# A change to a kernel

A Trainium2 kernel in raw Bass. Each change is traced through the code before it is run; then its result is given, and at the end why.

## The inputs

From the reference program:

~~~python
kernel_name = 'mk_flamingo_gated_d2_seqx_r4_f5c8e8'
~~~

The reference program's inputs, by name, type and shape:

~~~text
x: float32 [4, 512, 256]
ctx_1024: float32 [4, 512, 256]
mask_BxS2_bk1: bool [4, 512]
mask_SxS2_fk1: float32 [512, 512]
g_xattn: float32 [2]
g_ffn: float32 [2]
L0_xattn_relative_bias: float32 [1, 16, 512, 512]
L0_xattn_Wq: float32 [256, 256]
L0_xattn_bq: float32 [256]
L0_xattn_Wk: float32 [256, 256]
L0_xattn_bk: float32 [256]
L0_xattn_Wv: float32 [256, 256]
L0_xattn_bv: float32 [256]
L0_xattn_Wo: float32 [256, 256]
L0_xattn_bo: float32 [256]
L0_ffn_Wp1: float32 [256, 128]
L0_ffn_bp1: float32 [128]
L0_ffn_Wp2: float32 [128, 8]
L0_ffn_bp2: float32 [8]
L0_ffn_W1: float32 [8, 256, 512]
L0_ffn_b1: float32 [8, 512]
L0_ffn_W2: float32 [8, 512, 256]
L0_ffn_b2: float32 [8, 256]
L0_ffn_Wo: float32 [256, 256]
L0_ffn_bo: float32 [256]
L1_xattn_Wq: float32 [256, 256]
L1_xattn_bq: float32 [256]
L1_xattn_Wk: float32 [256, 256]
L1_xattn_bk: float32 [256]
L1_xattn_Wv: float32 [256, 256]
L1_xattn_bv: float32 [256]
L1_xattn_Wo: float32 [256, 256]
L1_xattn_bo: float32 [256]
L1_ffn_gate_w: float32 [8, 256]
L1_ffn_experts_gate_up: float32 [8, 704, 256]
L1_ffn_experts_down: float32 [8, 256, 352]
L1_ffn_shared_gate_w: float32 [704, 256]
L1_ffn_shared_up_w: float32 [704, 256]
L1_ffn_shared_down_w: float32 [256, 704]
L1_ffn_shared_expert_gate_w: float32 [1, 256]
~~~

## The kernel

This version passes the check below. Parts that the changes do not touch are left out, as marked.

~~~python
from contextlib import ExitStack
import concourse.bass as bass
from concourse import mybir
ALU = mybir.AluOpType
ACT = mybir.ActivationFunctionType
F32 = mybir.dt.float32
F32R = mybir.dt.float32r
U32 = mybir.dt.uint32
U8 = mybir.dt.uint8
I32 = mybir.dt.int32
P = 128
HP = P // 2
B, S, D = 4, 512, 256
H, DH = 16, 16
N = B * S
DC = D // P
TT = N // P
# ... lines 18 to 21 left out
HG = 4
# ... lines 23 to 31 left out
PARTS = 8
# ... lines 33 to 48 left out
def load_context(eng, w, a, ld, b):
    eng.dma_start(w.cT[:, :, b * S:(b + 1) * S],
                  a["ctxT"].rearrange("(c p) n -> p c n", p=P)[:, :, b * S:(b + 1) * S]).then_inc(ld.ctx[b], 16)
def load_rest(eng, sb, w, a, ld):
    L = "L0_xattn_"
# ... lines 54 to 65 left out
    eng.dma_start(w.bv[:, :], a[L + "bv"].partition_broadcast(P)).then_inc(ld.v, 16)
# ... lines 67 to 70 left out
def load_bias(eng, at, bias_dram, hg, j):
    slot = (hg * HG + j) % BIAS_SLOTS
    src = bias_dram.rearrange("h (p t) k -> h p t k", p=P)
    eng.dma_start(at.bias[slot], src[hg * HG + j]).then_inc(at.bias_loaded[slot], 16)
def load_operand(eng, at, dram, per_head_bias, which, hg, b, batches=1):
    dst = at.ks if which else at.qs
    parts = dram.qk[which].rearrange("(g j h) d s n -> g h d s j n", j=HG // 2, h=2)
    for row, part, times in RUNS[which]:
        row += 1 if per_head_bias and row == KS else 0
        for half in range(2):
            src = parts[hg, half, :, :, :, b * S:(b + batches) * S]
            if part is None:
# ... lines 83 to 85 left out
            for i in range(times):
                first = half * HP + row + i
                rows = slice(first, first + (2 * DH if part is None else (DH - 1) * times + 1), times)
                eng.dma_start(dst[rows, :, b % 2:b % 2 + batches, :].rearrange("p j b t -> p j (b t)").bitcast(F32),
                              src.bitcast(F32)).then_inc(at.qk_loaded[b % 2], 16)
def load_keymask(eng, at, dram, b, batches=1):
    src = dram.keymask[b:b + batches, :].rearrange("b t -> (b t)").unsqueeze(0).unsqueeze(1)
    for half in range(2):
        eng.dma_start(at.ks[half * HP + KS:half * HP + KS + 1, :, b % 2:b % 2 + batches, :].rearrange(
            "p j b t -> p j (b t)").bitcast(F32), src.to_broadcast([1, HG // 2, batches * S]).bitcast(F32)
                      ).then_inc(at.qk_loaded[b % 2], 16)
def load_qk(eng, at, dram, per_head_bias, hg, b):
    for which in range(2):
        load_operand(eng, at, dram, per_head_bias, which, hg, b)
    if per_head_bias:
        load_keymask(eng, at, dram, b)
def projection_phase(nc, sem, sb, w, at, a, dram, ld, tag):
    mask_kept, mask_stored = sem(tag + "mask_kept"), sem(tag + "mask_stored")
    consts, gates_ready, q_scaled = sem(tag + "consts"), sem(tag + "gates_ready"), sem(tag + "q_scaled")
    stats_done, mv_done, var_ready = sem(tag + "stats_done"), sem(tag + "mv_done"), sem(tag + "var_ready")
# ... lines 106 to 122 stand in the diff
    def part(n, i):
        return sb.parts[:, home[n // 2], i, n % 2, :]
    def store(eng, g, i):
        which, mo, b = place(2 * g)
        rows = dram.qk[which, mo * H // 2:(mo + 1) * H // 2, :, i, b * S:(b + 2) * S].rearrange("h d n -> (h d) n")
        eng.dma_start(rows.bitcast(F32), sb.parts[:, home[g], i, :, :].rearrange("p b t -> p (b t)").bitcast(F32)
                      ).then_inc(stored[g], 16)
# ... lines 130 to 139 stand in the diff
            load_rest(sp, sb, w, a, ld)
            sp.wait_ge(mask_kept, 1)
            sp.dma_start(dram.keymask.bitcast(F32), w.mf[:, :].bitcast(F32)).then_inc(mask_stored, 16)
            store_low(sp, 0)
            store_low(sp, 1)
            load_bias(sp, at, a["bias"], 0, 0)
            sp.wait_ge(mask_stored, 16)
            load_keymask(sp, at, dram, 0, 2)
            sp.wait_ge(stored[0], 32)
            load_operand(sp, at, dram, True, 1, 0, 0, 2)
            for j in range(1, HG - 1):
                load_bias(sp, at, a["bias"], 0, j)
            sp.wait_ge(consts, 3)
            store_low(sp, 4)
            sp.wait_ge(stored[4], 32)
            load_operand(sp, at, dram, True, 0, 0, 0, 2)
            store_low(sp, 5)
            load_bias(sp, at, a["bias"], 0, HG - 1)
            store_low(sp, KEY_LATE[0])
            sp.wait_ge(ld.o, 32)
        @block.gpsimd
        def _(pool):
# ... lines 162 to 173 left out
            nc.gpsimd.memset(at.vq[:, :, :, :, DH:DH + 1], 1.0).then_inc(consts, 1)
# ... lines 175 to 193 stand in the diff
                for c in range(DC):
# ... lines 195 to 201 left out
            def project(n):
                which, mo, b = place(n)
                if which == 0:
                    pe.wait_ge(xT_kept, b + 1)
# ... lines 206 to 209 left out
                src = w.cT if which else sb.xT
# ... lines 211 to 223 left out
            turn(2)
# ... lines 225 to 232 stand in the diff
            act.dma_start(w.bqk[:, 1, :], a["L0_xattn_bk"]).then_inc(ld.bk, 16)
# ... lines 234 to 237 left out
            def head(n):
                which, mo, b = place(n)
                act.wait_ge(proj_done, n + 1)
                if n == 2 * LAST:
# ... lines 242 to 250 stand in the diff
                nc.scalar.activation(sb.std[:, rows], sb.rstd[:, rows], ACT.Sqrt).then_inc(std_ready, 1)
            def keep_x(g):
                act.wait_ge(turned, g + 1)
                nc.scalar.activation(sb.xT[:, :, g * S:(g + 1) * S],
                                     sb.ps[:, 4 + 2 * (g % 2):6 + 2 * (g % 2), :], ACT.Copy).then_inc(xT_kept, 1)
            act.wait_ge(ld.bk, 16)
# ... lines 257 to 263 stand in the diff
            for n in range(5, NK):
                head(n)
            keep_x(0)
# ... lines 267 to 284 stand in the diff
        @block.vector
        def _(dve):
            def cut_parts(n):
                which, mo, b = place(n)
                dve.wait_ge(head_done, n + 1)
                if n == 2 * LAST:
# ... lines 291 to 301 stand in the diff
                    nc.vector.bn_stats(sb.stats[:, t, :], sb.x[:, t, :]).then_inc(stats_done, 1)
            def variance(i):
# ... lines 304 to 308 left out
                nc.vector.tensor_scalar(sb.rstd[:, rows], sb.mv[:, rows, 1], EPS, None, ALU.add).then_inc(var_ready, 1)
# ... lines 310 to 341 left out
            normalise(2)
# ... lines 343 to 355 stand in the diff
    qk_loaded, bias_loaded = at.qk_loaded, at.bias_loaded
# ... lines 357 to 364 left out
    out_kept = sem(tag + "out_kept")
# ... lines 366 to 371 stand in the diff
        for hg in range(GROUPS):
# ... lines 373 to 386 left out
    for n in range(HEADS):
        act_upto[n] = sum(len(act_tiles(i)) for i in range(n + 1))
# ... lines 389 to 402 left out
    for n in range(HEADS):
        ring_tiles(between(n)[0])
        if n % HG == 0 and n >= 2 * HG:
            ring_out()
# ... lines 407 to 412 stand in the diff
        return AHEAD + 4 * n + (2 if n else 0)
    def slot(b, j):
        return j + HG * (b % 2) if j < HG - 1 else j
    with nc.Block() as block:
        @block.sync
        def _(sp):
            def zero_slots(hg):
                sp.wait_ge(at.zeros_ready, 2)
                rows = slice(hg * SLOT_TILES // GROUPS, (hg + 1) * SLOT_TILES // GROUPS)
                dst = dram.xs.rearrange("(r p) d -> p r d", p=P)[:, rows, :]
                sp.dma_start(dst[:, :, 0:D], sb.zeros[:, :].unsqueeze(1).to_broadcast([P, SLOT_TILES // GROUPS, D])
                             ).then_inc(zeroed, 16)
                sp.dma_start(dst[:, :, D:DW], sb.spare[:, rows, :].bitcast(F32)).then_inc(zeroed, 16)
            def next_bias(hg, j):
# ... lines 427 to 429 left out
                load_bias(sp, at, bias_dram, hg + 1, j)
            if at.store_late is not None:
                at.store_late(sp)
            def body(hg, first, last):
                for b in range(at.loaded_ahead if first else 1, B):
                    sp.wait_ge(scores_done, (hg * 4 + b) * 16 + 16)
                    for stored in at.stored_early if first and b == 2 else ():
                        sp.wait_ge(*stored)
                    load_qk(sp, at, dram, per_head_bias, hg, b)
                    if per_head_bias and b == 1 and not (first or last):
                        next_bias(hg, 0)
# ... lines 441 to 446 stand in the diff
                if not last:
                    sp.wait_ge(scores_done, (hg * 4 + 4) * 16 + 16)
                    load_qk(sp, at, dram, per_head_bias, hg + 1, 0)
# ... lines 450 to 453 left out
        def _(pe):
            pe.nop().then_inc(scores_done, 32)
            def scores(u):
                for n, k in order[u:u + 2]:
                    hg, b, j = n // M, n % M // HG, n % HG
                    place = tile_place[at_order[n, k]]
                    loads = hg * 2 + b // 2 + 1 - (b % 2 if at.joint_load else 0)
# ... lines 461 to 464 left out
                    rows = slice(j % 2 * HP, j % 2 * HP + KEPT)
# ... lines 466 to 472 stand in the diff
                    if kt % 2 == 0:
# ... lines 474 to 482 left out
            def values(hg, b, kt):
                if kt == 0:
                    pe.wait_ge(exp_first, hg * B + b + 1)
# ... lines 486 to 491 stand in the diff
                    pair = at.pT[:, slot(b, j), kt // 2 * 2:kt // 2 * 2 + 2, :].rearrange(
# ... lines 493 to 497 left out
            def turn_out(hg, b):
# ... lines 499 to 503 left out
                                               sb.ident[:, :])
# ... lines 505 to 510 stand in the diff
                    u = tiles_issued(hg * M + m)
                    if not (first and b == 0):
                        values(*before(hg, b), j)
                    early, late = between(hg * M + m)
                    for i in range(0, early, 2) if u < len(order) else ():
# ... lines 516 to 524 stand in the diff
                        values(hg, B - 1, kt)
                    turn_out(hg, B - 1)
            groups(pe, body)
        @block.vector
        def _(dve):
            dve.nop().then_inc(biased, 2)
            dve.nop().then_inc(out_done, 1)
            def add_bias(u):
                n, k = order[u]
                hg, b, j = n // M, n % M // HG, n % HG
                bias = hg * HG + j if per_head_bias else 0
                if per_head_bias and b == 0 and k == 0:
                    dve.wait_ge(bias_loaded[bias % BIAS_SLOTS], (bias // BIAS_SLOTS + 1) * 16)
# ... lines 538 to 540 left out
                nc.vector.tensor_tensor_reduce(
                    at.s[n % 4][:, k, :], sb.ps[:, ring_bank(tile_place[u]), :], at.bias[bias % BIAS_SLOTS][:, k, :],
                    -1.0, 3.0e38, ALU.add, ALU.min, at.nmax[:, n % 4, k:k + 1]).then_inc(biased, 1)
# ... lines 544 to 549 left out
            def normalise(hg, b):
                dve.wait_ge(sums_ready, hg * B + b + 1)
                dst = sb.tok[:, b * QT:(b + 1) * QT, 0:D].rearrange("p t (g f) -> p g t f", g=GROUPS)
                nc.vector.tensor_tensor(
# ... lines 554 to 561 stand in the diff
                    u = tiles_issued(hg * M + m)
                    early, late = between(hg * M + m)
                    for i in range(early) if u < len(order) else ():
                        add_bias(u + i)
                    if j == 0 and not (first and b < 2):
                        invert_sums(*before(*before(hg, b)))
# ... lines 568 to 573 stand in the diff
                    invert_sums(hg, B - 1)
                    normalise(hg, B - 1)
            groups(dve, body)
        @block.scalar
        def _(act):
# ... lines 579 to 581 left out
            def subtract_max(n):
                for k in act_tiles(n):
                    act.wait_ge(biased, at_order[n, k] + 1 + 2)
                    s = at.s[n % 4][:, k, :]
                    nc.scalar.activation(s, s, ACT.Identity, bias=at.nmax[:, n % 4, k:k + 1],
# ... lines 587 to 596 left out
                                         sb.ps[:, 2:4, cols], ACT.Exp).then_inc(done, 1)
            def keep_out(hg, b):
# ... lines 599 to 612 stand in the diff
                        subtract_max(1)
                    if j == HG - 1:
# ... lines 615 to 624 left out
        def _(pool):
# ... lines 626 to 628 left out
            def subtract_max(n, k):
                pool.wait_ge(biased, at_order[n, k] + 1 + 2)
                s = at.s[n % 4][:, k, :]
                nc.gpsimd.tensor_scalar(s, s, -1.0, at.nmax[:, n % 4, k:k + 1],
# ... lines 633 to 638 stand in the diff
                    src[:, bass.ds(hg, 1), :, :].rearrange("p g t (j d) -> p (g t) j d", j=HG)).then_inc(v_ready, 1)
            for n, k in pool_tiles(0):
                subtract_max(n, k)
            def body(hg, first, last):
# ... lines 643 to 650 left out
def output_phase(nc, sem, sb, w, tag, args, m):
# ... lines 652 to 655 left out
    norm_done, turned, xT_kept = sem(tag + "norm_done"), sem(tag + "turned"), sem(tag + "xT_kept")
# ... lines 657 to 662 left out
    with nc.Block() as block:
        @block.sync
        def _(sp):
# ... lines 666 to 668 left out
        def _(pe):
# ... lines 670 to 679 left out
            def turn_normed(g):
                pe.wait_ge(norm_done, B * (g + 1))
                if g >= 2:
                    pe.wait_ge(xT_kept, g - 1)
# ... lines 684 to 697 left out
            def gate_logits(g):
                pe.wait_ge(xT_kept, g + 1)
# ... lines 700 to 733 left out
        def _(pool):
            nc.gpsimd.memset(m.gw[:, :, E1 + 1:GW], 0.0).then_inc(gw_padded, 1)
            for g in range(QT):
                xs = tile_of(sb.x, g)
                nc.gpsimd.tensor_tensor(xs, xs, w.bo[:, :].unsqueeze(1).to_broadcast([P, B, D]),
                                        ALU.add).then_inc(bias_added, 1)
        @block.scalar
        def _(act):
# ... lines 742 to 750 left out
            def keep_normed(g):
                act.wait_ge(turned, g + 1)
                nc.scalar.activation(turned_tile_of(g), banks(g), ACT.Copy).then_inc(xT_kept, 1)
# ... lines 754 to 768 left out
        def _(dve):
            def add(g):
                dve.wait_ge(bias_added, g + 1)
                for v in range(2):
                    dve.wait_ge(proj_done, 2 * g + v + 1)
                    xs = tile_of(sb.x, g)[:, 2 * v:2 * v + 2, :]
                    nc.vector.scalar_tensor_tensor(xs, sb.ps[:, 4 + 2 * (g % 2) + v, :].rearrange("p (a d) -> p a d", a=2), w.gate, xs,
                                                   ALU.mult, ALU.add).then_inc(added, 1)
            def statistics(g):
# ... lines 778 to 785 left out
                nc.vector.tensor_scalar(sb.rstd[:, B * g:B * (g + 1)], sb.mv[:, B * g:B * (g + 1), 1], EPS, None,
                                        ALU.add).then_inc(var_ready, 1)
# ... lines 788 to 796 left out
            for g in range(QT):
                add(g)
# ... lines 799 to 802 left out
def middle_phase(nc, sem, sb, w, at, a, dram, f, ld, stored, cleared, tag):
# ... lines 804 to 813 left out
    d_done, down_kept, v_copied = sem(tag + "d_done"), sem(tag + "down_kept"), sem(tag + "v_copied")
    hid_scaled, hid_added, consts = sem(tag + "hid_scaled"), sem(tag + "hid_added"), sem(tag + "consts")
    head_done, low_done = sem(tag + "head_done"), sem(tag + "low_done")
# ... lines 817 to 822 left out
        after = [key[2 * b], key[2 * b + 1]] + (query[b - 1] if b else []) + (query[b] if b == B - 1 else [])
# ... lines 824 to 829 left out
    d_release = [(v_copied, use[1] + 1) if use[0] == "v" else (down_kept, DC * use[1] + use[2] + 1)
# ... lines 831 to 837 left out
    def part_rows(use, part):
        which, b, mo = use
        rows = dram.qk[1 if which == "k" else 0, mo * H // 2:(mo + 1) * H // 2, :, part, b * S:(b + 1) * S]
# ... lines 841 to 844 left out
    with nc.Block() as block:
        @block.sync
        def _(sp):
# ... lines 848 to 852 left out
            L = "L1_xattn_"
            sp.dma_start(w.v[:, :, :], a[L + "Wv"].rearrange("(c p) n -> p c n", p=P)).then_inc(ld.v, 16)
            sp.dma_start(w.bv[:, :], a[L + "bv"].partition_broadcast(P)).then_inc(ld.v, 16)
            for b in range(B):
                sp.dma_start(w.cT[:, :, b * S:(b + 1) * S],
# ... lines 858 to 868 left out
            def store(m):
                sp.wait_ge(low_done, m + 1)
                sp.dma_start(part_rows(cuts[m], 1), sb.parts[:, m % PARTS, 1, :].bitcast(F32)
                             ).then_inc(stored[m % PARTS], 16)
# ... lines 873 to 880 left out
            sp.dma_start(at.bias[0], a["mask"].rearrange("(p t) k -> p t k", p=P)).then_inc(ld.mask, 16)
            load_expert(2)
            for m in range(2):
                store(m)
            load_expert(3)
            for m in range(2, len(cuts)):
                for b in range(2):
                    if m == cuts.index(query[b][0]) + 4:
                        for use in (key[2 * b], query[b][0]):
                            k = cuts.index(use)
                            sp.wait_ge(stored[k % PARTS], 32 * (k // PARTS + 1))
                        load_qk(sp, at, dram, False, 0, b)
                store(m)
            sp.wait_ge(ld.o, 32)
        @block.gpsimd
        def _(pool):
            for b in range(B):
                xs = tiles_of(sb.x, b)
                nc.gpsimd.tensor_tensor(xs, xs, w.bo[:, :].unsqueeze(1).to_broadcast([P, QT, D]),
                                        ALU.add).then_inc(bias_added, 1)
# ... lines 901 to 905 left out
            nc.gpsimd.iota(sb.spare[:, :, :], pattern=[[P, SLOT_TILES], [0, DW - D]], base=2 * N,
                           channel_multiplier=1).then_inc(at.zeros_ready, 1)
            pool.wait_ge(ffn_scaled, 1)
            for v in range(TT // 2):
                pool.wait_ge(norm_done, QT * (v // 2 + 1))
                xs, hs = sb.x[:, 2 * v:2 * v + 2, :], f.gh[:, v % 2, :, :]
                nc.gpsimd.tensor_tensor(xs, xs, f.bo[:, :].unsqueeze(1).to_broadcast([P, 2, D]),
                                        ALU.add).then_inc(hid_added, 1)
# ... lines 914 to 918 left out
                nc.gpsimd.tensor_tensor(xs, xs, hs, ALU.add).then_inc(hid_added, 1)
        @block.tensor
        def _(pe):
# ... lines 922 to 979 left out
            def project(use):
# ... lines 981 to 988 left out
                src = w.cT if which == "k" else sb.xT
# ... lines 990 to 994 left out
            def values(v):
# ... lines 996 to 998 left out
                for i in range(2):
                    t = 2 * v + i
                    for c in range(DC):
                        last = nc.tensor.matmul(sb.ps[:, d_bank(("v", v)), i * D:(i + 1) * D],
                                                w.cT[:, c, t * P:(t + 1) * P], w.v[:, c, :],
# ... lines 1004 to 1065 left out
        def _(act):
# ... lines 1067 to 1074 left out
            def route_gelu(b):
                act.wait_ge(r1_done, b + 1)
                nc.scalar.activation(f.r1[:, b:b + 1], sb.ps[:, 0, 0:1], ACT.Gelu, bias=f.bp1[:, 0:1]).then_inc(r1_kept, 1)
            def gelu(b, mo):
# ... lines 1079 to 1081 left out
                nc.scalar.activation(f.h[:, b % 2, mo, :], sb.ps[:, u_bank(ups[b][mo]), :], ACT.Gelu,
                                     bias=f.b1[:, b % 2, mo:mo + 1]).then_inc(gelu_done, 1)
            def head(use):
                m = cuts.index(use)
                act.wait_ge(u_done, u_order.index(use) + 1)
                if m >= PARTS:
                    act.wait_ge(stored[m % PARTS], 32 * (m // PARTS))
                nc.scalar.activation(sb.parts[:, m % PARTS, 0, :], sb.ps[:, u_bank(use), :], ACT.Identity,
                                     bias=bias_of(use)).then_inc(head_done, 1)
                act.wait_ge(head_done, m + 1)
                act.dma_start(part_rows(use, 0), sb.parts[:, m % PARTS, 0, :].bitcast(F32)).then_inc(stored[m % PARTS], 16)
# ... lines 1093 to 1129 left out
        def _(dve):
            def add_attention(b):
                dve.wait_ge(bias_added, b + 1)
                for v in range(2):
                    dve.wait_ge(o_done, 2 * b + v + 1)
                    xs = sb.x[:, QT * b + 2 * v:QT * b + 2 * v + 2, :].rearrange("p a d -> p (a d)")
                    nc.vector.scalar_tensor_tensor(xs, sb.ps[:, 2 + v, :], w.gate, xs,
                                                   ALU.mult, ALU.add).then_inc(added, 1)
            def add_ffn(b):
                for v in range(2):
# ... lines 1140 to 1142 left out
                    nc.vector.scalar_tensor_tensor(xs, sb.ps[:, 2 + v, :], f.gate03, xs,
                                                   ALU.mult, ALU.add).then_inc(added, 1)
            def statistics(k):
# ... lines 1146 to 1154 left out
                nc.vector.tensor_scalar(sb.rstd[:, QT * b:QT * (b + 1)], sb.mv[:, QT * b:QT * (b + 1), 1], EPS, None,
                                        ALU.add).then_inc(var_ready, 1)
# ... lines 1157 to 1167 left out
            def choose(b):
                dve.wait_ge(r2_done, b + 1)
                nc.vector.tensor_tensor(f.logits[:, b, :], sb.ps[0:1, 1, 0:E0], f.bp2[:, :], ALU.add).then_inc(logits_kept, 1)
# ... lines 1171 to 1174 left out
            def keep_v(v):
                dve.wait_ge(d_done, d_order.index(("v", v)) + 1)
                nc.vector.tensor_tensor(
                    sb.v[:, 2 * v:2 * v + 2, :], sb.ps[:, d_bank(("v", v)), :].rearrange("p (a d) -> p a d", a=2),
                    w.bv[:, :].unsqueeze(1).to_broadcast([P, 2, D]), ALU.add).then_inc(v_copied, 1)
            def keep_down(b):
                for mo in range(DC):
# ... lines 1182 to 1184 left out
                    nc.vector.tensor_scalar(f.rT[:, mo, :], sb.ps[:, d_bank(("down", b, mo)), :],
                                            f.b2[:, b % 2, mo:mo + 1], None, ALU.add).then_inc(down_kept, 1)
            def cut_parts(use):
                m = cuts.index(use)
                dve.wait_ge(head_done, m + 1)
                if m >= PARTS:
                    dve.wait_ge(stored[m % PARTS], 32 * (m // PARTS))
                nc.vector.scalar_tensor_tensor(sb.parts[:, m % PARTS, 1, :], sb.ps[:, u_bank(use), :], bias_of(use),
                                               sb.parts[:, m % PARTS, 0, :], ALU.add, ALU.subtract).then_inc(low_done, 1)
# ... lines 1194 to 1248 left out
def mixture_phase(nc, sem, sb, m, args, scr, zeroed, out):
# ... lines 1250 to 1263 left out
    xT_kept = sem("xT_kept")
# ... lines 1265 to 1295 left out
    with nc.Block() as block:
        @block.sync
        def _(sp):
# ... lines 1299 to 1329 left out
        def _(pool):
# ... lines 1331 to 1351 left out
            pool.wait_ge(zeroed, 16 * 2 * (H // HG))
# ... lines 1353 to 1378 left out
            def body(it, first, last):
                for u in range(step_tiles(last)):
# ... lines 1381 to 1383 left out
                    elif not first:
# ... lines 1385 to 1389 left out
            for b in range(B):
                pool.wait_ge(y_loaded[b], 16 * 2)
                rows = slice(QT * b, QT * (b + 1))
                nc.gpsimd.tensor_tensor(m.yg[1][:, rows, :], m.yg[0][:, rows, 0:D], m.yg[1][:, rows, :],
                                        ALU.add).then_inc(y_summed, 1)
        @block.tensor
        def _(pe):
# ... lines 1397 to 1438 left out
            def turn_x(it, u):
                pe.wait_ge(xg_loaded[u % 4], (it + (u // 4 + 1)) * 16)
                pe.wait_ge(xT_kept, it * 4 + (u + 1))
# ... lines 1442 to 1445 left out
            def up(it, u, e):
                pe.wait_ge(xT_kept, it * 4 + (u + 2))
# ... lines 1448 to 1479 left out
            def body(it, first, last):
                earlier = None if first else expert_of(it - 1, 3)
                for u in range(step_tiles(last)):
                    expert = expert_of(it, u)
                    if not (first and u == 0):
# ... lines 1485 to 1488 left out
                    if not (first and u == 0):
# ... lines 1490 to 1504 left out
        def _(act):
            act.nop().then_inc(xT_kept, 1)
# ... lines 1507 to 1520 left out
            def keep_x(it, u):
                act.wait_ge(x_turned, it * 4 + (u + 1 + 4))
                act.wait_ge(up_done, it * 4 + (u + 1))
                nc.scalar.activation(m.xgT[:, u % 2, :, :].rearrange("p c s -> p (c s)"), sb.ps[:, 4, 0:D],
                                     ACT.Copy).then_inc(xT_kept, 1)
# ... lines 1526 to 1535 left out
            def body(it, first, last):
                for u in range(step_tiles(last)):
                    if not (first and u == 0):
# ... lines 1539 to 1547 left out
        def _(dve):
# ... lines 1549 to 1555 left out
            def by_expert(col):
                return col.to_broadcast([P, TT, E])
            def gating():
# ... lines 1559 to 1569 left out
                link(nc.vector.tensor_reduce(m.sum[:, :], m.e[:, :, :], mybir.AxisListType.X, ALU.add))
                link(nc.vector.reciprocal(m.rsum[:, :], m.sum[:, :]))
                link(nc.vector.tensor_tensor(m.e[:, :, :], m.e[:, :, :], by_expert(m.rsum[:, :].unsqueeze(2)), ALU.mult))
# ... lines 1573 to 1580 left out
                iota = m.count[:, 0:E].unsqueeze(1).to_broadcast([P, TT, E])
# ... lines 1582 to 1584 left out
                nc.vector.tensor_tensor(m.hot[:, 2, :, :], m.hot[:, 0, :, :], m.hot[:, 1, :, :], ALU.add).then_inc(hot_ready, 1)
                shared_product(0, 0, 1)
                for c in range(2):
                    link(nc.vector.tensor_tensor(m.sel[:, :, :], m.hot[:, c, :, :], m.e[:, :, :], ALU.mult))
                    link(nc.vector.tensor_reduce(m.w[:, c, :], m.sel[:, :, :], mybir.AxisListType.X, ALU.add))
                dve.wait_ge(shared_gate, 1)
                link(nc.vector.tensor_scalar(m.sw[:, :], m.sw[:, :], 1.0, 3.0e38, ALU.add, ALU.min))
                link(nc.vector.reciprocal(m.w[:, 2, :], m.sw[:, :]))
                link(nc.vector.tensor_scalar(m.w[:, :, :], m.w[:, :, :], m.gate, None, ALU.mult))
            def slots():
# ... lines 1595 to 1598 left out
                for e in range(E):
                    last = nc.vector.tensor_tensor_scan(m.upto[:, :, e], m.tri[:, 1, 0:TT], m.total[:, :, e], 0.0,
                                                        ALU.mult, ALU.add)
                link(last)
                link(nc.vector.tensor_scalar(m.edge[:, :], m.count[:, 0:TT], float(P), None, ALU.mult))
                link(nc.vector.tensor_tensor(m.above[:, :, :], m.upto[:, TT - 1, :].unsqueeze(2).to_broadcast([P, E, TT]),
                                             m.edge[:, :].unsqueeze(1).to_broadcast([P, E, TT]), ALU.is_gt))
                link(nc.vector.tensor_reduce(m.tiles[:, :], m.above[:, :, :], mybir.AxisListType.X, ALU.add))
                link(nc.vector.tensor_tensor_scan(m.ends[:, :], m.tri[:, 1, 0:E], m.tiles[:, :], 0.0, ALU.mult, ALU.add))
# ... lines 1608 to 1610 left out
                link(nc.vector.tensor_tensor(m.upto[:, :, :], m.upto[:, :, :], before, ALU.add))
                link(nc.vector.tensor_tensor(m.upto[:, :, :], m.upto[:, :, :],
                                             m.starts[:, :].unsqueeze(1).to_broadcast(tile), ALU.add))
                shared_product(0, 0, 2)
                for c in range(2):
                    link(nc.vector.tensor_tensor(m.sel[:, :, :], m.hot[:, c, :, :], m.upto[:, :, :], ALU.mult))
                    link(nc.vector.tensor_reduce(m.slotf[:, c, :], m.sel[:, :, :], mybir.AxisListType.X, ALU.add))
                link(nc.vector.tensor_copy(m.slot[:, :, :], m.slotf[:, :, :]))
                link(nc.vector.tensor_tensor(m.past[:, :, :], m.count[:, :].unsqueeze(2).to_broadcast([P, ST, E]),
                                             m.ends[:, :].unsqueeze(1).to_broadcast([P, ST, E]), ALU.is_ge))
                link(nc.vector.tensor_reduce(m.tile_f[:, :], m.past[:, :, :], mybir.AxisListType.X, ALU.add))
# ... lines 1622 to 1636 left out
            def shared_add(half, b):
                for q in range(QT):
                    t = b * QT + q
                    dve.wait_ge(s_down, half * TT + t + 1)
                    nc.vector.scalar_tensor_tensor(sb.x[:, t, :], sb.ps[:, down_bank(half, b, q), 0:D], m.w[:, 2, t:t + 1],
                                                   sb.x[:, t, :], ALU.mult, ALU.add).then_inc(x_added, 1)
            def expert_add(b):
# ... lines 1644 to 1646 left out
                nc.vector.tensor_tensor(sb.x[:, rows, :], sb.x[:, rows, :], m.yg[1][:, rows, :],
                                        ALU.add).then_inc(y_added, 1)
# ... lines 1649 to 1666 left out
            def body(it, first, last):
                for u in range(step_tiles(last)):
# ... lines 1669 to 1671 left out
                    elif not first:
# ... lines 1673 to 1688 left out
def build(nc, a, out):
    ctx = ExitStack()
    with ctx:
        names = [0]
        layer_sems, used = [ctx.enter_context(ExitStack())], []
        def sem(name):
            used.append(layer_sems[0].enter_context(nc.semaphore(name)))
            return used[-1]
        def buffers(stack):
            def made(name, shape, dt):
                names[0] += 1
                return stack.enter_context(nc.sbuf_tensor(f"{name}_{names[0]}", shape, dt))
            return made
        def dram(name, shape, dt):
            return nc.dram_tensor(name, shape, dt, kind="Internal").ap()
        sb, buf = Names(), buffers(ctx)
        sb.x = buf("x", [P, TT, D], F32)
        sb.tok = buf("tok", [P, TT, DW], F32)
        sb.xT = buf("xT", [P, DC, N], F32)
        sb.ident = buf("ident", [P, P], F32)
        sb.stats = buf("stats", [P, TT, 6], F32)
        sb.mv = buf("mv", [P, TT, 2], F32)
        sb.std = buf("std", [P, TT], F32)
        sb.rstd = buf("rstd", [P, TT], F32)
        sb.gates = buf("gates", [P, 4], F32)
        sb.rawg = buf("rawg", [P, 4], F32)
        sb.gate03 = buf("gate03", [P, 1], F32)
        sb.warm = buf("warm", [P, 2], F32)
        sb.zeros = buf("zeros", [P, D], F32)
        sb.spare = buf("spare", [P, SLOT_TILES, DW - D], I32)
        sb.ps = ctx.enter_context(nc.psum_tensor("ps", [P, 8, 512], F32))
        aw = Names()
        aw.o = buf("o", [P, DC, D], F32)
        aw.bo = buf("bo", [P, D], F32)
        scratch = Names()
        scratch.keymask = dram("keymask_scratch", [B, S], F32R)
        scratch.xs = dram("slots_in", [SLOT_TILES * P, DW], F32)
        scratch.ys = dram("slots_out", [2 * N + SLOT_TILES * P, D], F32)
        scratch.qk = [dram(f"qk_scratch{i}", [2, H, DH, 2, N], F32R) for i in range(2)]
        def input_loads(layer):
            ld, made = Names(), lambda name: ctx.enter_context(nc.semaphore(f"L{layer}_{name}_loaded"))
            ld.k, ld.bk, ld.v, ld.q, ld.o, ld.mask, ld.gates = [made(s) for s in ("k", "bk", "v", "q", "o", "mask", "gates")]
            ld.x, ld.ctx = [made(f"x{b}") for b in range(B)], [made(f"ctx{b}") for b in range(B)]
            return ld
        def attention_buffers(layer, at, made):
            sb.v = made("v", [P, TT, D], F32)
            bias = made("bias", [P, HG if layer == 0 else 1, QT, S], F32)
            at.bias = [bias[:, i, :, :] for i in range(HG if layer == 0 else 1)]
            at.qs = made("qs", [P, HG // 2, 2, S], F32R)
# ... lines 1738 to 1753 stand in the diff
        projection_buffers(0, buffers(pm))
        ld = input_loads(0)
        for layer in range(2):
            if layer == 0:
                at.qk_loaded = [sem(f"qk_loaded{i}") for i in range(2)]
            at.bias_loaded = [sem(f"bias_loaded{j}") for j in range(BIAS_SLOTS if layer == 0 else 0)]
            dr = Names()
            dr.qk, dr.keymask, dr.xs = scratch.qk[layer], scratch.keymask, scratch.xs
            if layer == 0:
                projection_phase(nc, sem, sb, aw, at, a, dr, ld, "p0_")
            pm.close()
            with ExitStack() as am:
# ... lines 1766 to 1772 left out
                at.oT = buf("oT", [P, S], F32)
# ... lines 1774 to 1780 stand in the diff
                attention_buffers(1, at, buffers(mem))
                projection_buffers(1, buffers(pm))
                ld = input_loads(1)
            aw.gate = sb.gates[:, layer:layer + 1]
            with ExitStack() as fm:
                if layer == 0:
# ... lines 1787 to 1807 left out
                    stored = [ctx.enter_context(nc.semaphore(f"L1_stored{i}")) for i in range(PARTS)]
# ... lines 1809 to 1811 left out
                    layer_sems[0] = ctx.enter_context(ExitStack())
# ... lines 1813 to 1819 stand in the diff
                    m.gw = buf("gw", [P, DC, GW], F32)
# ... lines 1821 to 1824 left out
                    m.sum = buf("sum", [P, TT], F32)
# ... lines 1826 to 1865 left out
                    output_phase(nc, sem, sb, aw, "o1_", a, m)
                    mixture_phase(nc, sem, sb, m, a, scratch, zeroed, out)
def load_gate(sp, m, a, router_loaded):
    sp.dma_start(m.gw[:, :, 0:E1 + 1], a["gate_w"].rearrange("(c p) e -> p c e", p=P)).then_inc(router_loaded, 16)
    for half in range(2):
# ... lines 1871 to 1877 left out
    for chunk, row, h, src, n in SHARED_ROWS[half]:
        sp.dma_start(m.sdn[row:row + n, half, chunk, :], a["down"][E1 + h, src:src + n, :]
                     ).then_inc(m.half_loaded[half], 16)
def kernel(**inputs):
# ... lines 1882 to 1891 left out
    laid = {
        "x": i["x"],
        "ctxT": i["ctx_1024"].reshape(N, D).T,
        "keymask": i["mask_BxS2_bk1"].view(_np.uint32),
        "mask": i["mask_SxS2_fk1"],
        "bias": i["L0_xattn_relative_bias"][0],
# ... lines 1898 to 1922 left out
~~~

## The check

Each version is built for the chip and then run in the instruction-level simulator with its race detector on. The run must end, and the outputs must be finite and agree with the reference within bounds. A version can fail by a data race, a semaphore race, a deadlock, NaN or inf, wrong values, a read of memory that it has not written, or a refusal by the build. The simulator fills memory that was never written with NaN and refuses most reads of bytes that still belong to an earlier tile.

## Change 1, to the kernel above

~~~diff
--- before.py
+++ after.py
@@ -106,17 +106,16 @@
     std_ready, rstd_ready = sem(tag + "std_ready"), sem(tag + "rstd_ready")
     norm_done, turned, xT_kept = sem(tag + "norm_done"), sem(tag + "turned"), sem(tag + "xT_kept")
     proj_done, head_done, low_done = sem(tag + "proj_done"), sem(tag + "head_done"), sem(tag + "low_done")
-    v_done, v_copied = sem(tag + "v_done"), sem(tag + "v_copied")
     NK = DC * B
     NT = 2 * NK
-    NV = TT // 2
     KEY_EARLY, KEY_LATE, QUERY_EARLY, QUERY_LATE = (0, 1), (2, 3), (4, 5), (6, 7)
     FIRST, LAST = KEY_EARLY[0], QUERY_LATE[-1]
     home = {g: i for i, g in enumerate(KEY_EARLY[1:] + QUERY_EARLY + KEY_LATE + QUERY_LATE)}
     home[FIRST] = home[LAST]
     stored = [sem(tag + f"stored{g}") for g in range(NT // 2)]
-    at.loaded_ahead, at.joint_load = 2, True
-    at.stored_early = [(stored[g], 32) for g in KEY_EARLY + QUERY_EARLY]
+    at.loaded_ahead, at.joint_load, at.first_late_v = 2, True, 0
+    at.stored_first = [(stored[g], 32) for g in (KEY_EARLY[1], QUERY_EARLY[0])]
+    at.stored_early = [(stored[g], 32) for g in KEY_EARLY + QUERY_EARLY + KEY_LATE[:1]]
     at.stored_late = [(stored[g], 32) for g in KEY_LATE + QUERY_LATE]
     def place(n):
         return 1 if n < NK else 0, n % NK // B, n % B
@@ -130,10 +129,16 @@
     def store_low(sp, g):
         sp.wait_ge(low_done, 2 * g + 2)
         store(sp, g, 1)
+    def store_head(act, g):
+        act.wait_ge(head_done, 2 * g + 2)
+        store(act, g, 0)
     def store_late(sp):
         for g in KEY_LATE[1:] + QUERY_LATE:
             store_low(sp, g)
-    at.store_late = store_late
+    def store_late_heads(act):
+        for g in KEY_LATE:
+            store_head(act, g)
+    at.store_late, at.store_late_heads = store_late, store_late_heads
     with nc.Block() as block:
         @block.sync
         def _(sp):
@@ -175,19 +180,6 @@
             pool.wait_ge(consts, 5)
         @block.tensor
         def _(pe):
-            def project_v(v):
-                if v == 0:
-                    pe.wait_ge(ld.v, 32)
-                    pe.wait_ge(xT_kept, B)
-                if v >= 4:
-                    pe.wait_ge(v_copied, v - 3)
-                for i in range(2):
-                    t = 2 * v + i
-                    for c in range(DC):
-                        last = nc.tensor.matmul(sb.ps[:, 4 + v % 4, i * D:(i + 1) * D],
-                                                w.cT[:, c, t * P:(t + 1) * P], w.v[:, c, :],
-                                                start=(c == 0), stop=(c == DC - 1))
-                last.then_inc(v_done, 1)
             def turn(g):
                 if g >= 2:
                     pe.wait_ge(xT_kept, g - 1)
@@ -225,8 +217,6 @@
             turn(3)
             for n in range(NK + 2, NT):
                 project(n)
-            for v in range(NV):
-                project_v(v)
         @block.scalar
         def _(act):
             load_context(act, w, a, ld, 0)
@@ -242,9 +232,6 @@
                     act.wait_ge(stored[FIRST], 32)
                 nc.scalar.activation(part(n, 0), sb.ps[:, n % 4, :], ACT.Identity,
                                      bias=w.bqk[:, which, mo:mo + 1]).then_inc(head_done, 1)
-            def store_head(g):
-                act.wait_ge(head_done, 2 * g + 2)
-                store(act, g, 0)
             def root(i):
                 rows = slice(i * TT // 2, (i + 1) * TT // 2)
                 act.wait_ge(var_ready, i + 1)
@@ -257,7 +244,7 @@
             for n in range(4):
                 head(n)
                 if n % 2:
-                    store_head(n // 2)
+                    store_head(act, n // 2)
             root(0)
             head(4)
             root(1)
@@ -267,18 +254,16 @@
             keep_x(1)
             head(NK)
             head(NK + 1)
-            store_head(4)
+            store_head(act, 4)
             keep_x(2)
             keep_x(3)
             head(NK + 2)
             head(NK + 3)
-            store_head(5)
-            for g in KEY_LATE:
-                store_head(g)
+            store_head(act, 5)
             for g in QUERY_LATE:
                 head(2 * g)
                 head(2 * g + 1)
-                store_head(g)
+                store_head(act, g)
             act.wait_ge(ld.gates, 32)
             nc.scalar.activation(sb.gates[:, :], sb.rawg[:, :], ACT.Tanh).then_inc(gates_ready, 1)
             nc.scalar.activation(sb.warm[:, 1:2], sb.ident[:, 0:1], ACT.Exp)
@@ -291,11 +276,6 @@
                     dve.wait_ge(stored[FIRST], 32)
                 nc.vector.scalar_tensor_tensor(part(n, 1), sb.ps[:, n % 4, :], w.bqk[:, which, mo:mo + 1],
                                                part(n, 0), ALU.add, ALU.subtract).then_inc(low_done, 1)
-            def keep_v(v):
-                dve.wait_ge(v_done, v + 1)
-                nc.vector.tensor_tensor(
-                    sb.v[:, 2 * v:2 * v + 2, :], sb.ps[:, 4 + v % 4, :].rearrange("p (a d) -> p a d", a=2),
-                    w.bv[:, :].unsqueeze(1).to_broadcast([P, 2, D]), ALU.add).then_inc(v_copied, 1)
             def statistics(b):
                 dve.wait_ge(ld.x[b], 16)
                 for t in range(QT * b, QT * b + QT):
@@ -343,13 +323,11 @@
             normalise(3)
             for n in range(NK, NT):
                 cut_parts(n)
-            for v in range(NV):
-                keep_v(v)
             dve.wait_ge(gates_ready, 1)
             nc.vector.tensor_scalar(sb.gate03[:, :], sb.gates[:, 2:3], 0.3, None, ALU.mult)
             dve.wait_ge(ld.o, 32)
             nc.vector.tensor_scalar(w.bo[:, :], w.bo[:, :], sb.gates[:, 0:1], None, ALU.mult)
-def attention_phase(nc, sem, sb, at, dram, bias_dram, zeroed, tag):
+def attention_phase(nc, sem, sb, w, at, dram, ld, bias_dram, zeroed, tag):
     per_head_bias = bias_dram is not None
     KEPT = 3 * DH + 1 if per_head_bias else 3 * DH
     LOADS = 2 * sum(times for which in range(2) for _, _, times in RUNS[which]) + (2 if per_head_bias else 0)
@@ -366,6 +344,7 @@
     out_turned = sem(tag + "out_turned")
     sums_ready = sem(tag + "sums_ready")
     out_done = sem(tag + "out_done")
+    v_done, v_copied = sem(tag + "v_done"), sem(tag + "v_copied")
     GROUPS = H // HG
     M = HG * B
     def groups(eng, body):
@@ -407,6 +386,11 @@
         ring_tiles(between(n)[1])
     ring_out()
     ring_out()
+    late_v = range(at.first_late_v, TT // 2)
+    NV = len(late_v)
+    among_scores = max(NV - HG, 0)
+    def v_bank(i):
+        return 6 - i if i < among_scores else 6
     def ring_bank(place):
         return (0, 1, 7)[place % 3]
     def tiles_issued(n):
@@ -441,6 +425,7 @@
                     for stored in at.stored_late if first and b == 2 else ():
                         sp.wait_ge(*stored)
                     if per_head_bias and first and b == 2:
+                        sp.wait_ge(v_copied, NV)
                         next_bias(hg, 0)
                     if zeroed is not None and b == 2:
                         zero_slots(hg)
@@ -466,7 +451,22 @@
                     nc.tensor.matmul(sb.ps[:, ring_bank(place), :],
                                      at.qs[rows, j // 2, b % 2, k * P:(k + 1) * P],
                                      at.ks[rows, j // 2, b % 2, :], start=True, stop=True).then_inc(scores_done, 1)
+            def project_v(i, halves):
+                if i == 0 and 0 in halves:
+                    pe.wait_ge(ld.v, 32)
+                if i > among_scores and 0 in halves:
+                    pe.wait_ge(v_copied, i)
+                for half in halves:
+                    t = 2 * late_v[i] + half
+                    for c in range(DC):
+                        last = nc.tensor.matmul(sb.ps[:, v_bank(i), half * D:(half + 1) * D],
+                                                w.cT[:, c, t * P:(t + 1) * P], w.v[:, c, :],
+                                                start=(c == 0), stop=(c == DC - 1))
+                if 1 in halves:
+                    last.then_inc(v_done, 1)
             def turn(hg, m):
+                if hg == 0 and m == 0 and among_scores:
+                    pe.wait_ge(v_copied, among_scores)
                 pe.wait_ge(less_max, act_upto[hg * M + m])
                 pe.wait_ge(pool_less_max, pool_upto[hg * M + m])
                 for kt in range(QT):
@@ -486,6 +486,8 @@
                 else:
                     pe.wait_ge(exp1 if kt >= 2 else exp0, hg * M + HG * b + HG + 1)
                 if kt == 0:
+                    if NV and hg == 0 and b == 0:
+                        pe.wait_ge(v_copied, NV)
                     pe.wait_ge(v_ready, hg * B + b + 1)
                     pe.wait_ge(out_kept, hg * B + b + 1)
                 for j in range(HG):
@@ -505,6 +507,8 @@
                 last.then_inc(out_turned, 1)
             for u in range(0, AHEAD, 2):
                 scores(u)
+                if u // 2 < among_scores:
+                    project_v(u // 2, (0, 1))
             def body(hg, first, last):
                 for m in range(M):
                     b, j = m // HG, m % HG
@@ -516,9 +520,13 @@
                         scores(u + i)
                     if j == 0 and not (first and b < 2):
                         turn_out(*before(*before(hg, b)))
+                    if NV and first and b == 0:
+                        project_v(among_scores + j, (0,))
                     turn(hg, m)
                     for i in range(early, early + late, 2) if u + early < len(order) else ():
                         scores(u + i)
+                    if NV and first and b == 0:
+                        project_v(among_scores + j, (1,))
                 if last:
                     turn_out(hg, B - 2)
                     for kt in range(QT):
@@ -554,8 +562,18 @@
                     dst[:, bass.ds(hg, 1), :, :].rearrange("p g t (j d) -> p (g t) j d", j=HG),
                     turned_out(hg, b)[:, :, :, 0:DH], at.rsum[:, :, :].unsqueeze(3).to_broadcast([P, QT, HG, DH]),
                     ALU.mult).then_inc(out_done, 1)
+            def keep_v(i):
+                v = late_v[i]
+                dve.wait_ge(v_done, i + 1)
+                nc.vector.tensor_tensor(
+                    sb.v[:, 2 * v:2 * v + 2, :], sb.ps[:, v_bank(i), :].rearrange("p (a d) -> p a d", a=2),
+                    w.bv[:, :].unsqueeze(1).to_broadcast([P, 2, D]), ALU.add).then_inc(v_copied, 1)
+            for stored in at.stored_first:
+                dve.wait_ge(*stored)
             for u in range(AHEAD):
                 add_bias(u)
+                if u % 2 and u // 2 < among_scores:
+                    keep_v(u // 2)
             def body(hg, first, last):
                 for m in range(M):
                     b, j = m // HG, m % HG
@@ -568,6 +586,8 @@
                         normalise(*before(*before(hg, b)))
                     for i in range(early, early + late) if u + early < len(order) else ():
                         add_bias(u + i)
+                    if NV and first and b == 0:
+                        keep_v(among_scores + j)
                 if last:
                     invert_sums(hg, B - 2)
                     normalise(hg, B - 2)
@@ -599,14 +619,18 @@
                 act.wait_ge(av_done, hg * B + b + 1 + 2)
                 act.wait_ge(out_turned, hg * B + b + 1)
                 nc.scalar.activation(at.oT[:, :], sb.ps[:, 6, :], ACT.Copy).then_inc(out_kept, 1)
+            if at.store_late_heads is not None:
+                at.store_late_heads(act)
             subtract_max(0)
             for stored in at.stored_early:
                 act.wait_ge(*stored)
             def body(hg, first, last):
                 for m in range(M):
                     b, j = m // HG, m % HG
-                    for stored in at.stored_late if first and m == HG else ():
+                    for stored in at.stored_late if first and m == 2 else ():
                         act.wait_ge(*stored)
+                    if NV and first and m == HG:
+                        act.wait_ge(v_copied, NV)
                     if j == 3 and not (first and b == 0):
                         keep_out(*before(hg, b))
                     if first and m == 0:
@@ -633,6 +657,9 @@
                                         ALU.mult, ALU.add).then_inc(pool_less_max, 1)
             def keep_values(hg, b):
                 pool.wait_ge(av_done, hg * B + b + 1)
+                made = sum(v < 2 * b + 2 for v in late_v)
+                if hg == 0 and made:
+                    pool.wait_ge(v_copied, made)
                 src = sb.v[:, b * QT:(b + 1) * QT, :].rearrange("p t (g f) -> p g t f", g=GROUPS)
                 nc.gpsimd.tensor_copy(
                     at.vq[:, b % 2, :, :, 0:DH],
@@ -1738,16 +1765,19 @@
             at.ks = made("ks", [P, HG // 2, 2, S], F32R)
             at.vq = made("vq", [P, 2, QT, HG, VW], F32)
         def projection_buffers(layer, made):
+            def context():
+                aw.v = made("v", [P, DC, D], F32)
+                aw.bv = made("bv", [P, D], F32)
+                aw.cT = made("cT", [P, DC, N], F32)
             aw.qk = made("qk", [P, 2, DC, D], F32)
-            aw.v = made("v", [P, DC, D], F32)
             aw.bqk = made("bqk", [P, 2, DC], F32)
-            aw.bv = made("bv", [P, D], F32)
-            aw.cT = made("cT", [P, DC, N], F32)
             if layer == 0:
                 aw.m8 = made("m8", [B, S // 4], U32)
                 aw.mf = made("mf", [B, S], F32R)
                 sb.parts = made("parts", [P, DC * B - 1, 2, 2, S], F32R)
+                context()
             else:
+                context()
                 sb.parts = made("parts", [P, PARTS, 2, S], F32R)
         mem, pm, at = ExitStack(), ExitStack(), Names()
         attention_buffers(0, at, buffers(mem))
@@ -1774,7 +1804,7 @@
                 if layer == 0:
                     at.bias.append(buf("bias_more", [P, QT, S], F32)[:, :, :])
                 zeroed = sem("zeroed") if layer == 1 else None
-                attention_phase(nc, sem, sb, at, dr, a["bias"] if layer == 0 else None, zeroed, f"a{layer}_")
+                attention_phase(nc, sem, sb, aw, at, dr, ld, a["bias"] if layer == 0 else None, zeroed, f"a{layer}_")
             mem.close()
             if layer == 0:
                 mem, pm = ExitStack(), ExitStack()
@@ -1813,7 +1843,7 @@
                     middle_phase(nc, sem, sb, aw, at, a, next_dr, f, ld, stored, cleared, "m_")
                     first_layer.close()
                     at.stored_early, at.stored_late = [(done, STORED) for done in stored], []
-                    at.store_late = None
+                    at.store_late, at.store_late_heads, at.stored_first, at.first_late_v = None, None, [], TT // 2
                     at.loaded_ahead, at.joint_load = 2, False
                 else:
                     m, buf = Names(), buffers(fm)
~~~

### Trace

1. Hunks in order.
- Projection setup: drops `v_done`, `v_copied`, `NV`; adds `at.first_late_v = 0` and `at.stored_first` for g=1,4; puts g=2 into `stored_early`.
- `store_head` takes an engine; `store_late_heads` stores heads g=2,3.
- PE, ACT, DVE: the value projection and its copies leave this phase, as do the stores of heads 2,3.
- Attention gains `w`, `ld`, two semaphores, `late_v`, `among_scores`, `v_bank` (banks 6,5,4,3, then 6).
- SP waits `v_copied` before the first `next_bias`.
- PE: `project_v` in the preamble and split around `turn`, with waits in `turn` and `values`.
- DVE: `stored_first` waits and `keep_v`.
- ACT: late stores, `stored_late` at m==2, `v_copied` at m==HG.
- Pool: `keep_values` waits on `v_copied`.
- Allocation: layer 0 puts `v`, `bv`, `cT` after `parts`. The call sites and the layer 1 reset follow.

2. Layout. Is `cT` overwritten after `pm.close()` while PE still reads it? Bytes per partition, new order: qk 4096, bqk 16, m8 512, mf 2048, so `parts` begins near 6672. Each home is 8192. In order: g1 6672, g4 14864, g5 23056, g2 31248, g3 39440, g6 47632, g7/g0 55824, end 64016. Then v to 66064, bv to 67088, cT to 83472.

3. The `am` lines before `at.oT` are left out. `slot` gives seven pT slots of 8192. The old code bounds the layout: `parts` then began near 26128, DVE waited on no store in attention, and ACT waited on the late stores only at m==4. If the first 16 KiB of `am` hold score buffers and pT follows, both old rules hold. A full 32 KiB of scores there would have met old g1, so the other scores may lie elsewhere; this is an inference.

4. With that layout in the new order: scores at 0–16384 meet g1 and g4, which are exactly `stored_first`. Slot 0 (to 24576) meets g4, g5; slot 1 (to 32768) meets g5, g2, all in `stored_early`. Slots 2–4 meet g2, g3, g6, g7, covered by `stored_late` at m==2. Slot 5 (57344–65536) meets g7/g0 and `v`; slot 6 meets `v`, `bv`, `cT`. These slots belong to odd b, from m==5, behind `act.wait_ge(v_copied, NV)` at m==4.

5. `oT` and `bias_more` then fall around `cT`. `oT` is written by `keep_out`, which starts after b=0. `bias_more` is written by `next_bias(0, 0)`, slot 4 of the bias, behind `sp.wait_ge(v_copied, NV)`. `nmax` is the small buffer that DVE writes early. Had it stood past pT, the old layout would have put it on g6 or g7 bytes with no DVE wait, so the passing version argues against that. Its line is left out.

6. Are the stores closed? g1: ACT stores its head and SP does `store_low(sp, 1)` in the projection. g4 likewise. g2: SP's low store is in the projection, its head store is ACT's `store_late_heads`, issued before ACT waits on `stored_early`. g3's low comes from `store_late` at the start of SP's block. Every 32 is reached without a circular wait.

7. Preamble PSUM. `project_v(0..3)` write banks 6,5,4,3, disjoint from `ring_bank` 0,1,7. `turn(0,0)` waits `v_copied` 4 before the transposes that ACT reads from banks 2:4 and, apparently, 4:6. Each matmul pair finishes one half before the other starts, so the second half's `start` clears no bits still needed.

8. Is bank 6 rewritten too soon at i=4? `project_v(4, (0,))` precedes `turn(0,0)`, and `if i > among_scores` is 4 > 4, false, so no explicit wait protects keep_v(0)'s read. DVE runs `add_bias(0)`, `add_bias(1)`, `keep_v(0)`, `add_bias(2)`. Three ring banks serve the preamble tiles, so PE's later scores must wait for `biased` increments that follow `keep_v(0)`; the exact wait is in a left-out line. The Trainium skill's PSUM page states that VectorE's queue is strict FIFO. The passing code also links only the last of several scans before reading all of their outputs. The bank is thus protected transitively, provided that ring wait reaches past tile 1.

9. i=5,6,7 wait `v_copied` 5,6,7, meaning keep_v(4),(5),(6) have read bank 6. `values(0,0)` waits for 8 before it can use bank 6. ACT's `keep_out` read of bank 6 comes later.

10. Deadlock. At m=0 PE issues half 0, `turn`, late scores, half 1; DVE takes late adds, `keep_v(4)`. At m=1 PE's half 0 needs only the previous `keep_v`. The last trip, m=3, gives `v_done` 8, then `v_copied` 8, before `values` at m=4. Pool needs 2 for b=0 and 4 for b=1, both from the preamble; b=2 needs `av_done` 3, which already follows `values(0,0)`.

11. The preamble must supply i=0..3: PE at u=0,2,4,6 and DVE at u=1,3,5,7, so AHEAD must be at least 8. Its definition is left out. A value of 6 would leave `turn(0,0)` waiting for ever; nothing printed gives that value.

12. Operands and loads. PE waits `ld.v` 32, which covers `v` and `bv`; DVE reaches `bv` through `v_done`. The context loads were already needed by the key projections. DVE adds one PSUM and one SBUF input into SBUF, which is legal. `hg` indexes Python dicts such as `act_upto[hg * M + m]`, so `hg == 0` is an integer test.

13. Layer 1: `first_late_v = 8` gives an empty range, NV=0, `made`=0, no `v` work; `stored_first` is empty and both late callbacks are None. The layer 1 buffers keep `context()` before `parts`.

14. Weighing: the riskiest accesses are PE's reads of `cT` after `pm.close()`, guarded by ACT's and SP's waits on `v_copied` NV, and the reuse of bank 6 at i=4, guarded through the ring. The hidden AHEAD and `am` order remain as risks. The waits match the layout closely, so a pass is expected.

Verdict before the run: it passes the check (chance of passing: 75 in 100).

### Result

The version passed the check. It also gave the right result on a Trainium2 chip.

## Why change 1 passed

A near version failed with a data race:

~~~text
RaceCondition: Single-core race (core 0)
WRITE(s_66) without proper synchronization with prior op READ(parts_43) that updates L1_stored1 to 48, but this WRITE only waited on L1_stored1 >= 32. The prior op is SDMA packets on HWDGE queue of Activation (qActDynamicHW) engines 0,1,2,3,4,5,6,7,8,9,10,11,12,13,14,15 (#21 on engine 0).
Prior Instruction I-6458 : ACT DMACopy wait:S[m_head_done]>=10 out=[dt.float32@qk_scratch1_set+524800:[[4096, 128], [1, 512]]] in=[dt.float32@parts_43_set+1024:[[8192, 128], [1, 512]]] queue=qActDynamicHW mode=Copy oob_is_err=True cce_op=AluOpType.bypass single_packet=False ant_dge_precooked=True  update:S[L1_stored1]+=16
[cut]
~~~

From that version to this one:

~~~diff
--- before.py
+++ after.py
@@ -1766,4 +1766,8 @@
             at.vq = made("vq", [P, 2, QT, HG, VW], F32)
         def projection_buffers(layer, made):
+            def context():
+                aw.v = made("v", [P, DC, D], F32)
+                aw.bv = made("bv", [P, D], F32)
+                aw.cT = made("cT", [P, DC, N], F32)
             aw.qk = made("qk", [P, 2, DC, D], F32)
             aw.bqk = made("bqk", [P, 2, DC], F32)
@@ -1772,9 +1776,8 @@
                 aw.mf = made("mf", [B, S], F32R)
                 sb.parts = made("parts", [P, DC * B - 1, 2, 2, S], F32R)
+                context()
             else:
+                context()
                 sb.parts = made("parts", [P, PARTS, 2, S], F32R)
-            aw.v = made("v", [P, DC, D], F32)
-            aw.bv = made("bv", [P, D], F32)
-            aw.cT = made("cT", [P, DC, N], F32)
         mem, pm, at = ExitStack(), ExitStack(), Names()
         attention_buffers(0, at, buffers(mem))
~~~

The easiest place to break was layer 1, where DVE writes the score buffers with no wait on the stores: the change sets `at.stored_first` to `[]`, and in the printed lines only ACT, after its `subtract_max(0)`, and SP, at `b == 2`, wait on `at.stored_early`. What keeps this right is `context()` before `sb.parts` in the `else` branch. Layer 1's `parts` then begins near 4096+16+2048+1024+16384 = 23568 bytes, and its part slot 1 is near 27664–31760. The bytes below are `w` buffers, chiefly `cT`.

In the near version `parts` came straight after `qk` and `bqk`, near 4112, with slot 1 near 8208–12304. The message names a write of `s_66` against ACT's store of `parts_43` at element 1024, which is slot 1, head half. `m_head_done>=10` means m=9, the slot's second use, which raises `L1_stored1` to 48. The writer, likely DVE's `add_bias`, had waited only for 32, which matches `cut_parts`: `32 * (m // PARTS)` at m=9.

The rule comes from the message: a compute write over bytes that a DMA still reads must be ordered after that DMA's completion, for instance by a wait on its full count. Layer 0 needs the opposite order, since PE now reads `cT` during attention; there `stored_first` guards the low `parts`. The exact place of `s` is not printed.

The trace in hindsight. The forecast was right. Steps 4, 5 and 8 decided it for layer 0: stores guard the low bytes, `v_copied` guards `cT`, and the ring orders bank 6. The layout sums recount: 6672, 64016 and 83472.

Step 13 is thin: "The layer 1 buffers keep `context()` before `parts`" is true, but it was not tested as the guard of layer 1's unwaited score writes, which is where the near version failed.

Steps 3 to 5 rested on left-out `am` lines, step 8 on a left-out ring wait, step 11 on the unseen AHEAD. The pass shows that AHEAD does not leave `turn(0,0)` waiting and that the checker finds no race in those overlaps; it does not print the layout itself.

To carry over. When a change reorders buffers in a region that the next phase reuses, compute each layer's byte offsets apart and check, for the first unwaited writer of the next phase, whether it lands on bytes that a DMA store may still be reading.
